# A change to a kernel

A Trainium2 kernel in raw Bass. Each change is traced through the code before it is run; then its result is given, and at the end why.

## The inputs

From the reference program:

~~~python
kernel_name = 'mk_vit_tower_postln_d2_tok_img1024_r4_d89858'
~~~

The reference program's inputs, by name, type and shape:

~~~text
x: float32 [16, 96, 96, 3]
L0_tok_W_proj: float32 [256, 768]
L0_tok_b_proj: float32 [256]
L0_tok_pos_emb: float32 [36, 256]
L0_attn_Wk: float32 [256, 256]
L0_attn_Wq: float32 [256, 256]
L0_attn_Wv: float32 [256, 256]
L0_attn_Wu: float32 [256, 256]
L0_attn_kln_w: float32 [16]
L0_attn_kln_b: float32 [16]
L0_attn_qln_w: float32 [16]
L0_attn_qln_b: float32 [16]
L0_ffn_cn_w1: float32 [256, 256]
L0_ffn_cn_b1: float32 [256]
L0_ffn_cn_w2: float32 [256, 128]
L0_ffn_cn_b2: float32 [128]
L0_ffn_cn_w3: float32 [128, 64]
L0_ffn_cn_b3: float32 [64]
L0_ffn_cn_w4: float32 [64, 1]
L0_ffn_cn_b4: float32 [1]
L0_ffn_gc_w1: float32 [256, 128]
L0_ffn_gc_b1: float32 [128]
L0_ffn_gc_w2: float32 [128, 64]
L0_ffn_gc_b2: float32 [64]
L0_ffn_gc_w3: float32 [64, 1]
L0_ffn_gc_b3: float32 [1]
L0_ffn_adaptive_range: float32 [1]
L1_attn_Wq: float32 [256, 256]
L1_attn_bq: float32 [256]
L1_attn_Wk: float32 [256, 256]
L1_attn_bk: float32 [256]
L1_attn_Wv: float32 [256, 256]
L1_attn_bv: float32 [256]
L1_attn_Wo: float32 [256, 256]
L1_attn_bo: float32 [256]
L1_ffn_Wr: float32 [256, 64]
L1_ffn_br: float32 [64]
L1_ffn_Wup: float32 [64, 256, 64]
L1_ffn_bup: float32 [64, 64]
L1_ffn_Wgate: float32 [64, 256, 64]
L1_ffn_bgate: float32 [64, 64]
L1_ffn_Wdown: float32 [64, 64, 256]
L1_ffn_bdown: float32 [64, 256]
~~~

## The kernel

This version passes the check below. Parts that the changes do not touch are left out, as marked.

~~~python
from contextlib import ExitStack
import numpy as np
import concourse.bass as bass
from concourse import mybir
F32 = mybir.dt.float32
F32R = mybir.dt.float32r
ALU = mybir.AluOpType
ACT = mybir.ActivationFunctionType
AX = mybir.AxisListType
P = 128
B, SEQ, E = 16, 36, 256
NT = B * SEQ
HALF = NT // 2
EC = E // P
KD = 768 // P
HEADS, HD = 16, 16
HPC = P // HD
QP = 64
PAIRS = B // 2
TRI = 3
NTRI = 6
TT, TTN = 96, 6
NX, XH = 64, 64
XP = NX // 2
GROUP = 64
NG = NT // GROUP
BUDGET = NG * 16
EPS = 1e-5
NEG = -1e30
CYCLES = 3
WU = 2 * XP
WS = 4
AHEAD = 3
TURN = {"scores": 2, "shift": 15, "sums": 17, "groups": 17, "selected": 26, "counts": 28, "total": 31}
FB = 6
CST = {}
def _constants():
    parts = []
    at = 0
    def put(name, a):
        nonlocal at
        full = np.zeros((P, a.shape[1]), np.float32)
        full[:a.shape[0]] = a
        CST[name] = (at, a.shape[1])
        parts.append(full)
        at += a.shape[1]
    p = np.arange(P)
    same_head = (p[:, None] // HD == p[None, :] // HD).astype(np.float32)
    put("ident", np.eye(P, dtype=np.float32))
    put("center", np.eye(P, dtype=np.float32) - same_head / HD)
    put("head_mean", same_head / HD)
    put("all_mean", np.full((P, P), 1.0 / E, np.float32))
    put("ones", np.ones((P, P), np.float32))
    put("same_half", (p[:, None] // NX == p[None, :] // NX).astype(np.float32))
    put("same_expert", (p[:, None] % NX == p[None, :] % NX).astype(np.float32))
    put("to_both", (p[:, None] == p[None, :] % NX).astype(np.float32))
    put("to_second", ((p[:, None] + NX) == p[None, :]).astype(np.float32))
    h = np.arange(E) // HD
    put("v_mask", (h[None, :] % TRI == (np.arange(TRI * SEQ) // SEQ)[:, None]).astype(np.float32))
    q = p % QP
    causal = np.where((np.arange(SEQ)[None, :] > q[:, None]) & (q[:, None] < SEQ), NEG, 0.0)
    put("causal", causal.astype(np.float32))
    put("head_of", (p[:, None] // HD == np.arange(HPC)[None, :]).astype(np.float32))
    put("sign", np.where(p < 64, 1.0, -1.0).astype(np.float32)[:, None])
    put("minus_sign", np.where(p < 64, -1.0, 1.0).astype(np.float32)[:, None])
    put("eps", np.full((P, 1), EPS, np.float32))
    half = HD // 2
    inv = (np.float32(1.0) / np.float32(10000.0) ** (np.arange(0, HD, 2, dtype=np.float32) / np.float32(HD))).astype(np.float32)
    ang = (np.arange(SEQ, dtype=np.float32)[None, :] * inv[:, None]).astype(np.float32)
    put("cos", np.cos(ang)[p % half])
    put("sin", np.sin(ang)[p % half] * np.where(p % HD < half, -1.0, 1.0)[:, None].astype(np.float32))
    put("before", (np.arange(NX)[None, :] < np.arange(NX)[:, None]).astype(np.float32))
    return np.concatenate(parts, axis=1)
CONST = _constants()
PAR = ["kln_w", "kln_b", "qln_w", "qln_b", "b_proj", "b_proj1", "cn_b1", "cn_b11", "cn_b2", "cn_b3", "cn_b4",
       "gc_b1", "gc_b2", "gc_b3", "ar", "bq", "bq1", "bk", "bk1", "bv", "bv1", "bo", "bo1"]
PCOL = {n: i for i, n in enumerate(PAR)}
NPAR = len(PAR)
SHUFFLE = [p - 8 if p % 16 >= 8 else p + 8 for p in range(32)]
def build(nc, d, out):
    ctx = ExitStack()
    with ctx:
        def sb(name, shape, dt=F32):
            return ctx.enter_context(nc.sbuf_tensor(name, shape, dt))
        def sem(name):
            return ctx.enter_context(nc.semaphore(name))
        ps = ctx.enter_context(nc.psum_tensor("ps", [P, 8, 512], F32))
        big_at = -(-nc.sbuf_base // 32) * 32
        big = sb("big", [P, EC * HPC * NT])
        tmp = sb("tmp", [P, 4224])
# ... lines 91 to 109 left out
        xc = sb("xc", [P, EC, NT])
        qt = sb("qt", [P, EC, NT + QP])
        kc = res
        def part(area, at, *shape, rows=P):
            n = int(np.prod(shape))
            flat = area[0:rows, at:at + n]
            if len(shape) == 1:
                return flat
            axes = "abcd"[:len(shape)]
            return flat.rearrange(f"p ({' '.join(axes)}) -> p {' '.join(axes)}",
                                  **{x: k for x, k in zip(axes[1:], shape[1:])})
# ... lines 121 to 146 left out
        gth = sb("gth", [P, B])
        gco = sb("gco", [P, 2])
        cg = sb("cg", [P, B])
        nk = NG - 1
        lg = part(tmp, 0, TTN, NX, rows=TT)
        sc = part(tmp, 384, TTN // 2, 2, NX, rows=TT)
        se = part(tmp, 768, HALF)
        wk = part(tmp, 1056, HALF)
        srt = part(tmp, 1344, HALF)
        junk = part(tmp, 1632, NT)
        junk2 = part(tmp, 2208, NT, rows=NX)
        cum = part(tmp, 2208, HALF)
        ine = part(tmp, 2496, HALF)
        mask = part(tmp, 2784, HALF)
        msc = part(tmp, 3072, HALF)
        rden = part(tmp, 3360, HALF)
        ma = cx[0:NX, 0, :]
        mb = cx[0:NX, 1, :]
        dg = kc[0:NX, 0, :].rearrange("p (g e) -> p g e", e=NX)
        gall = kc[0:NX, 1, :]
        eq = part(big, 0, nk, HALF)
        gt = part(big, nk * HALF, nk, HALF)
        lm = sb("lm", [TT, TTN])
        ls = sb("ls", [TT, TTN])
        lr = sb("lr", [TT, TTN])
        st = sb("st", [NX, 2 * NG])
        st2 = sb("st2", [P, 2 * NG])
        rank = sb("rank", [NX, 2 * NG])
        sel = sb("sel", [NX, NG])
        dsel = sb("dsel", [NX, NG])
        dsel2 = sb("dsel2", [P, NG])
        cnt = sb("cnt", [P, 2 * nk])
        base = sb("base", [P, nk])
        fs_dram = nc.dram_tensor("fs_dram", (NX, NT), F32, kind="Internal").ap()
        fb = part(tmp, 0, FB, NT)
        fst = sb("fst", [P, HALF])
        uu = qt[:].rearrange("p c n -> p (c n)")[:, 0:2 * NT].rearrange("p (s n) -> p s n", s=2)
        vv = hb
        hw = hb
        before = xc[0:NX].rearrange("p c n -> p (c n)")[:, 0:2 * NT - NX]
        parts = nc.alloc_sbuf_tensor_at("parts", [P, 2 * EC * NT + WS * 2 * E], F32R, offset=big_at + 4 * 2 * nk * HALF)
        x_hi = parts[:, 0:EC * NT].rearrange("p (c n) -> p c n", c=EC)
        x_lo = parts[:, EC * NT:2 * EC * NT].rearrange("p (c n) -> p c n", c=EC)
        h_parts = parts[:, 0:2 * 2 * NT].rearrange("p (s part n) -> p s part n", s=2, part=2)
        w_parts = parts[:, 2 * EC * NT:].rearrange("p (s part n) -> p s part n", s=WS, part=2)
        ofin = part(big, 0, TTN, E, rows=TT)
        bn = sb("bn", [TT, TTN, 6])
        ag = sb("ag", [TT, TTN, 2])
        sdf = sb("sdf", [TT, TTN])
        rsf = sb("rsf", [TT, TTN])
        def C(name, rows=P):
            a, n = CST[name]
            return cst[0:rows, a:a + n]
        def par_col(name, rows=P):
            return par[0:rows, PCOL[name]:PCOL[name] + 1]
        ident = C("ident")
# ... lines 203 to 272 left out
        s_se_ready = sem("s_se_ready")
        s_srt_ready = sem("s_srt_ready")
        s_sh_psum = sem("s_sh_psum")
        s_m_ready = sem("s_m_ready")
        s_st_ready = sem("s_st_ready")
        s_st_psum = sem("s_st_psum")
        s_dg_ready = sem("s_dg_ready")
        s_g_psum = sem("s_g_psum")
        s_d_ready = sem("s_d_ready")
        s_d_psum = sem("s_d_psum")
        s_cnt_ready = sem("s_cnt_ready")
        s_cnt_psum = sem("s_cnt_psum")
        s_mk_ready = sem("s_mk_ready")
        s_sum_psum = sem("s_sum_psum")
        s_fs_ready = sem("s_fs_ready")
        s_ug_psum = sem("s_ug_psum")
        s_ug_ready = sem("s_ug_ready")
        s_hh_ready = sem("s_hh_ready")
        s_xhi_ready = sem("s_xhi_ready")
# ... lines 292 to 303 left out
        s_dve_n = sem("s_dve_n")
        s_act_n = sem("s_act_n")
        s_pool_n = sem("s_pool_n")
# ... lines 307 to 309 left out
        def hs_(half):
            return slice(half * HALF, (half + 1) * HALF)
        def split(ap):
            return ap.rearrange("p (b t) -> p b t", t=SEQ)
        @block.sync
        def _(sp):
# ... lines 316 to 338 left out
            for p in range(XP):
                if p >= FB:
                    sp.wait_ge(s_hw_ready, p - FB + 1)
                for j in range(2):
                    sp.dma_start(fb[XH * j:XH * j + XH, p % FB, :],
                                 fs_dram[2 * p + j:2 * p + j + 1, :].to_broadcast([XH, NT])).then_inc(s_fb_ld[p % FB], 16)
            for i in range(TTN):
                sp.wait_ge(s_out_ready, i + 1)
# ... lines 347 to 355 left out
        def layer_in(layer):
            return ha if layer == 0 else hb
        def pass_io(cy):
            return [(hb, res), (res, xc), (xc, res)][cy]
        @block.tensor
        def _(pe):
            def proj(w, x, bank, half_first=True):
                for half in range(2):
                    for c in range(EC):
                        for k in range(EC):
                            ins = pe.matmul(ps[:, bank + 2 * c + half, 0:HALF], w[:, k, c * P:(c + 1) * P],
                                            x[:, k, hs_(half)], start=(k == 0), stop=(k == EC - 1))
                return ins
# ... lines 369 to 397 left out
            def attention(layer):
# ... lines 399 to 419 left out
                pe.wait_ge(s_ld_a0v, 16)
                def scores(n, i):
                    if i >= 2:
                        pe.wait_ge(s_s_read if layer == 0 else s_sub_ready, n - 1)
                    for j in range(2):
                        b = 2 * i + j
                        for c in range(EC):
                            ins = pe.matmul(ps[QP * j:QP * j + QP, 2 * (i % 2) + c, 0:HPC * SEQ],
                                            qt[:, c, b * SEQ:b * SEQ + QP], kb[:, c, :, b * SEQ:(b + 1) * SEQ],
                                            start=True, stop=True)
                    ins.then_inc(s_s_psum, 1)
                def values(n, i):
                    if n:
                        pe.wait_ge(s_vm_ready, n)
                    for j in range(2):
                        pe.wait_ge(s_xr_ready, 2 * n + j + 1)
                        for k in range(EC):
                            ins = pe.matmul(ps[0:TRI * SEQ, 6, j * E:(j + 1) * E], xr[:, j, k, :], w[:, 2, k, :],
                                            start=(k == 0), stop=(k == EC - 1))
                    ins.then_inc(s_v_psum, 1)
# ... lines 440 to 453 left out
                def weigh(n):
                    pe.wait_ge(s_turned, n + layer + 1)
                    pe.wait_ge(s_vm_ready, n + 1)
                    if n:
                        pe.wait_ge(s_o_ready, n)
                    for j in range(2):
                        for t in range(NTRI):
                            a, b_ = TRI * HD * t, min(TRI * HD * (t + 1), E)
                            ins = pe.matmul(ps[QP * j:QP * j + QP, 7, a:b_], pt[:, n % 2, t, QP * j:QP * j + QP],
                                            vm[:, n % 2, j, a:b_], start=True, stop=True)
                    ins.then_inc(s_o_psum, 1)
# ... lines 465 to 484 left out
            pe.wait_ge(s_g1r, 1)
            pe.matmul(ps[0:64, 3, 336:336 + B], gw2, gg1[:], start=True, stop=True).then_inc(s_g2p, 1)
            pe.wait_ge(s_g2r, 1)
            pe.matmul(ps[:, 3, 352:352 + B], gw3, gg2[:], start=True, stop=True).then_inc(s_g3p, 1)
            pe.wait_ge(s_ld_cn, 16)
            pe.wait_ge(s_g3r, 1)
# ... lines 491 to 521 left out
            def route(step):
                if step == "scores":
                    pe.wait_ge(s_sc_ready, 1)
                    for i in range(TTN // 2):
                        ins = pe.transpose(ps[:, 3, i * TT:(i + 1) * TT],
                                           sc[:, i, :, :].rearrange("p h e -> p (h e)"), ident[0:TT, 0:TT])
                    ins.then_inc(s_tr_psum, 1)
                elif step == "shift":
                    pe.wait_ge(s_srt_ready, 1)
                    pe.matmul(ps[0:NX, 2, 0:HALF], ident[:, NX:P], srt[:], start=True, stop=True).then_inc(s_sh_psum, 1)
                elif step == "sums":
                    pe.wait_ge(s_st_ready, 1)
                    pe.matmul(ps[:, 1, 0:2 * NG], both, st[:], start=True, stop=True).then_inc(s_st_psum, 1)
                elif step == "groups":
                    pe.wait_ge(s_dg_ready, 1)
                    for j, bank in enumerate((0, 2)):
                        pe.matmul(ps[0:NX, bank, 0:HALF], C("ones", NX)[:, 0:NX],
                                  dg[:].rearrange("p g e -> p (g e)")[:, hs_(j)], start=True, stop=True)\
                          .then_inc(s_g_psum, 1)
                elif step == "selected":
                    pe.wait_ge(s_d_ready, 1)
                    pe.matmul(ps[:, 0, 0:NG], both, dsel[:], start=True, stop=True).then_inc(s_d_psum, 1)
                elif step == "counts":
                    pe.wait_ge(s_cnt_ready, nk)
                    pe.matmul(ps[:, 2, 0:nk], C("same_expert"), cnt[:, 0:nk], start=True, stop=False)
                    pe.matmul(ps[:, 2, 0:nk], C("to_second"), cnt[:, nk:2 * nk], start=False, stop=True)\
                      .then_inc(s_cnt_psum, 1)
                elif step == "total":
                    pe.wait_ge(s_mk_ready, 1)
                    pe.matmul(ps[:, 3, 0:HALF], C("same_half"), msc[:], start=True, stop=True).then_inc(s_sum_psum, 1)
            pe.wait_ge(s_ld_wr, 32)
            pe.wait_ge(s_x_ready, 6)
            for i in range(TTN):
                for k in range(EC):
                    ins = pe.matmul(ps[0:TT, 3, i * NX:(i + 1) * NX], ha[:, k, i * TT:(i + 1) * TT], wr[:, k, :],
                                    start=(k == 0), stop=(k == EC - 1))
            ins.then_inc(s_lg_psum, 1)
            pe.wait_ge(s_xhi_ready, 1)
            pe.wait_ge(s_xlo_ready, 1)
            for u in range(WU):
                if u % 2 == 0:
                    for step, turn_ in TURN.items():
                        if turn_ == u // 2:
                            route(step)
                pe.wait_ge(s_whi_ready, u + 1)
                pe.wait_ge(s_wlo_ready, u + 1)
                if u >= 2:
                    pe.wait_ge(s_ug_ready, u - 1)
                for half in range(2):
                    for k in range(EC):
                        for w_part, x_part in ((0, x_hi), (0, x_lo), (1, x_hi)):
                            ins = pe.matmul(ps[:, 4 + 2 * (u % 2) + half, 0:HALF],
                                            w_parts[:, u % WS, w_part, k * P:(k + 1) * P], x_part[:, k, hs_(half)],
                                            start=(k == 0 and w_part == 0 and x_part is x_hi),
                                            stop=(k == EC - 1 and w_part == 1))
                ins.then_inc(s_ug_psum, 1)
            for step, turn_ in TURN.items():
                if turn_ >= XP:
                    route(step)
            pe.wait_ge(s_fs_ready, 1)
            for p in range(XP):
                pe.wait_ge(s_whi_ready, WU + p + 1)
                pe.wait_ge(s_wlo_ready, WU + p + 1)
                pe.wait_ge(s_hhi_ready, p + 1)
                pe.wait_ge(s_hlo_ready, p + 1)
                for half in range(2):
                    for c in range(EC):
                        for w_part, h_part in ((0, 0), (0, 1), (1, 0)):
                            ins = pe.matmul(ps[:, 2 * c + half, 0:HALF],
                                            w_parts[:, (WU + p) % WS, w_part, c * P:(c + 1) * P],
                                            h_parts[:, p % 2, h_part, hs_(half)],
                                            start=(p == 0 and w_part == 0 and h_part == 0), stop=False)
# ... lines 594 to 608 left out
        def _(act):
# ... lines 610 to 612 left out
            for m in range(2):
                act.wait_ge(s_w_psum, m + 1)
                act.activation(wkc[:, m].rearrange("p c n -> p (c n)"), ps[:, 4 + m, :], ACT.Copy)\
                   .then_inc(s_w_ready, 1)
            def bank4(first, half=None):
                return ps[:, first:first + 4, 0:HALF].rearrange("p (c h) n -> p c h n", c=EC)
            def halves(x):
                return x[:, :, 0:NT].rearrange("p c (h n) -> p c h n", h=2)
            def norm(n):
                for half in range(2):
                    act.wait_ge(s_xc_ready, 2 * n + half + 1)
                    act.activation(sq[:, :, hs_(half)], xc[:, :, hs_(half)], ACT.Square).then_inc(s_sqn_ready, 1)
                for half in range(2):
                    act.wait_ge(s_var_psum, 2 * n + half + 1)
                    act.activation(sd[:, 0, hs_(half)], ps[:, 6 + half, 0:HALF], ACT.Sqrt, bias=C("eps"))\
                       .then_inc(s_sdn_ready, 1)
            def attention(layer):
                if layer == 0:
                    act.wait_ge(s_kcopy, 1)
                    act.activation(sq, kc[:], ACT.Square).then_inc(s_sq_k, 1)
                    act.wait_ge(s_kcopy, 2)
                    act.activation(sd, cx[:], ACT.Square).then_inc(s_sq_q, 1)
# ... lines 635 to 647 left out
                def exps(n):
                    act.wait_ge(s_sub_ready, n + 1)
                    if n >= 2:
                        act.wait_ge(s_turn_psum, n - 1 + layer)
                        act.wait_ge(s_rs_done, n - 1)
                    act.activation(psb[:, n % 2, 0:HEADS, :], ssb[:, n % 2], ACT.Exp, scale=0.25)\
                       .then_inc(s_p_ready, 1)
# ... lines 655 to 710 left out
            def split_weights(u):
                if u >= WS:
                    if u - WS < WU:
                        act.wait_ge(s_ug_psum, u - WS + 1)
                    else:
                        act.wait_ge(s_y_psum, u - WS - WU + 1)
                w_ = w_in[:, u].rearrange("p c n -> p (c n)") if u < WU else wdown[:, u - WU]
                act.activation(w_parts[:, u % WS, 0], w_, ACT.Copy).then_inc(s_whi_ready, 1)
# ... lines 719 to 739 left out
            for p in range(XP):
# ... lines 741 to 743 left out
                else:
                    act.wait_ge(s_ug_psum, WU)
                act.activation(h_parts[:, p % 2, 0], hw[:, p % 2], ACT.Copy).then_inc(s_hhi_ready, 1)
                if p + AHEAD < XP:
# ... lines 748 to 751 left out
        def _(pool):
            for j in range(2):
                pool.memset(psb[:, j, HEADS:NTRI * TRI, :], 0.0).then_inc(s_pool_n, 1)
            for layer in range(2):
                x = layer_in(layer)
                if layer == 0:
                    pool.wait_ge(s_h0_ready, 4)
                else:
                    pool.wait_ge(s_x_ready, 4)
                for i in range(PAIRS):
                    if layer or i:
                        pool.wait_ge(s_v_psum, PAIRS * layer + i)
                    for j in range(2):
                        b = 2 * i + j
                        rep = x[:, :, b * SEQ:(b + 1) * SEQ].unsqueeze(2).to_broadcast([P, EC, TRI, SEQ])
                        pool.tensor_copy(xr[:, j].rearrange("p k (r t) -> p k r t", r=TRI), rep).then_inc(s_xr_ready, 1)
            pool.wait_ge(s_ld_cst, 16)
            pool.wait_ge(s_x_ready, 6)
            last = NT - NX
            pool.memset(before[:, 0:last], 1.0).then_inc(s_pool_n, 1)
            pool.tensor_copy(before[:, last:NT], C("before", NX)).then_inc(s_pool_n, 1)
            pool.memset(before[:, NT:NT + last], 0.0).then_inc(s_pool_n, 1)
            def split_weights(u):
                pool.wait_ge(s_whi_ready, u + 1)
                w_ = w_in[:, u].rearrange("p c n -> p (c n)") if u < WU else wdown[:, u - WU]
                pool.tensor_tensor(w_parts[:, u % WS, 1], w_, w_parts[:, u % WS, 0].bitcast(F32), ALU.subtract)\
                    .then_inc(s_wlo_ready, 1)
            for u in range(AHEAD):
                split_weights(u)
            for u in range(WU):
                split_weights(u + AHEAD)
                if u % 2:
                    p = u // 2
                    pool.wait_ge(s_ug_ready, u + 1)
                    pool.tensor_tensor(hh[:, p], uu[:, p % 2], vv[:, p % 2], ALU.mult).then_inc(s_hh_ready, 1)
            for p in range(XP - AHEAD):
                split_weights(WU + p + AHEAD)
        @block.vector
        def _(v):
            marked = [0]
            def mark(ins):
                marked[0] += 1
                return ins.then_inc(s_dve_n, 1)
            def chain(ins):
                mark(ins)
                v.wait_ge(s_dve_n, marked[0])
            v.wait_ge(s_ld_par, 16)
            v.wait_ge(s_ld_cst, 16)
            v.wait_ge(s_ld_pos, 16)
            v.wait_ge(s_pool_n, 2)
            chain(v.tensor_scalar(gco[:, 0:1], par_col("cn_b4"), 0.5, None, ALU.mult))
            v.tensor_scalar(gco[:, 1:2], par_col("gc_b3"), 0.5, None, ALU.mult).then_inc(s_pool_ready, 1)
            for c in range(EC):
                mark(v.tensor_scalar(posb[:, c], posb[:, c], par_col("b_proj1" if c else "b_proj"), None, ALU.add))
            v.wait_ge(s_dve_n, marked[0])
            v.wait_ge(s_tok_psum, 1)
            for c in range(EC):
# ... lines 809 to 812 left out
            def halves(x):
                return x[:, :, 0:NT].rearrange("p c (h n) -> p c h n", h=2)
            def norm(n, dst):
                for half in range(2):
                    v.wait_ge(s_mean_psum, 2 * n + half + 1)
# ... lines 818 to 829 left out
            def attention(layer):
# ... lines 831 to 857 left out
                else:
                    cosb = C("cos").unsqueeze(1).to_broadcast([P, EC * B, SEQ])
                    sinb = C("sin").unsqueeze(1).to_broadcast([P, EC * B, SEQ])
                    def blocks(x):
                        return x[:, :, 0:NT].rearrange("p c (b t) -> p (c b) t", t=SEQ) if x is not qt else None
# ... lines 863 to 871 left out
                    v.wait_ge(s_qb_ready, 2)
                    v.wait_ge(s_dve_n, marked[0])
                    chain(v.stream_shuffle(rs[:], cx[:], SHUFFLE))
                    mark(v.tensor_tensor(blocks(rs), blocks(rs), sinb, ALU.mult))
                    chain(v.tensor_tensor(blocks(cx), blocks(cx), cosb, ALU.mult))
                    v.tensor_tensor(qt[:, :, 0:NT], cx[:], rs[:], ALU.add).then_inc(s_qk_ready, 1)
                n0 = PAIRS * layer
                def spread(a):
                    return a.unsqueeze(2).to_broadcast([P, HEADS, SEQ])
                def keep_values(n):
                    v.wait_ge(s_v_psum, n + 1)
                    if n >= 2:
                        v.wait_ge(s_o_psum, n - 1)
                    v.tensor_tensor(vm[:, n % 2], ps[0:TRI * SEQ, 6, :].rearrange("p (j e) -> p j e", j=2),
                                    C("v_mask", TRI * SEQ).unsqueeze(1).to_broadcast([TRI * SEQ, 2, E]), ALU.mult)\
                     .then_inc(s_vm_ready, 1)
                def shift(n, i):
                    a = n % 2
                    pss = ps[:, 2 * a:2 * a + 2, 0:HPC * SEQ].rearrange("p c (h t) -> p c h t", t=SEQ)
# ... lines 891 to 894 left out
                    if layer == 0:
                        causal = C("causal").unsqueeze(1).unsqueeze(1).to_broadcast([P, EC, HPC, SEQ])
                        v.tensor_tensor(sh, pss, causal, ALU.add).then_inc(s_s_read, 1)
                        v.wait_ge(s_s_read, n + 1)
                        chain(v.tensor_reduce(mx[:, a], ssb[:, a], AX.X, ALU.max))
                        v.tensor_tensor(ssb[:, a], ssb[:, a], spread(mx[:, a]), ALU.subtract).then_inc(s_sub_ready, 1)
                    else:
                        mv = mx[:, a].rearrange("p (c h) -> p c h", c=EC)
                        chain(v.tensor_reduce(mv, pss, AX.X, ALU.max))
                        v.tensor_tensor(sh, pss, mv.unsqueeze(3).to_broadcast([P, EC, HPC, SEQ]), ALU.subtract)\
                         .then_inc(s_sub_ready, 1)
                def sums(n):
                    a = n % 2
                    v.wait_ge(s_p_ready, n + 1)
                    v.tensor_reduce(sm[:, a], psb[:, a, 0:HEADS, :], AX.X, ALU.add).then_inc(s_rs_done, 1)
                    v.wait_ge(s_rs_done, n + 1)
                    chain(v.reciprocal(rc[:, a], sm[:, a]))
                def keep_weighed(n):
                    a = n % 2
                    v.wait_ge(s_o_psum, n + 1)
                    if n >= 2:
                        v.wait_ge(s_turn_psum, n + layer)
                    v.tensor_tensor(osb[:, a].rearrange("p (h d) -> p h d", d=HD),
                                    ps[:, 7, 0:E].rearrange("p (h d) -> p h d", d=HD),
                                    rc[:, a].unsqueeze(2).to_broadcast([P, HEADS, HD]), ALU.mult)\
                     .then_inc(s_o_ready, 1)
# ... lines 921 to 973 left out
            v.wait_ge(s_xhi_ready, 1)
            v.tensor_tensor(x_lo, ha[:], x_hi.bitcast(F32), ALU.subtract).then_inc(s_xlo_ready, 1)
            v.wait_ge(s_lg_psum, 1)
            v.wait_ge(s_ld_wr, 32)
            chain(v.tensor_tensor(lg[:], ps[0:TT, 3, 0:TTN * NX].rearrange("p (i e) -> p i e", e=NX),
                                  br[:].unsqueeze(1).to_broadcast([TT, TTN, NX]), ALU.add))
            chain(v.tensor_reduce(lm[:], lg[:], AX.X, ALU.max))
            v.tensor_tensor(lg[:], lg[:], lm[:].unsqueeze(2).to_broadcast([TT, TTN, NX]), ALU.subtract)\
             .then_inc(s_lg_sub, 1)
            v.wait_ge(s_lg_exp, 1)
            chain(v.tensor_reduce(ls[:].rearrange("p (i h) -> p i h", h=2), sc[:], AX.X, ALU.add))
            chain(v.reciprocal(lr[:], ls[:]))
            flat = sc[:].rearrange("p i h e -> p (i h) e")
            v.tensor_tensor(flat, flat, lr[:].unsqueeze(2).to_broadcast([TT, TTN, NX]), ALU.mult)\
             .then_inc(s_sc_ready, 1)
            v.wait_ge(s_tr_psum, 1)
            mark(v.tensor_copy(wk[:], ps[:, 3, 0:HALF]))
            v.tensor_copy(se[:], ps[:, 3, 0:HALF]).then_inc(s_se_ready, 1)
            v.wait_ge(s_dve_n, marked[0])
            for k in range(HALF // 8):
                ins = v.max(srt[:, 8 * k:8 * k + 8], wk[:])
                if k == HALF // 8 - 1:
                    ins.then_inc(s_srt_ready, 1)
                    v.wait_ge(s_srt_ready, 1)
                else:
                    chain(ins)
                    chain(v.match_replace(wk[:], srt[:, 8 * k:8 * k + 8], wk[:], -1.0))
            mark(v.tensor_copy(ma[:, 0:HALF], srt[0:NX, :]))
            v.wait_ge(s_sh_psum, 1)
            ins = v.tensor_copy(ma[:, HALF:NT][:, ::-1], ps[0:NX, 2, 0:HALF])
            ins.then_inc(s_m_ready, 1)
            v.wait_ge(s_m_ready, 1)
            v.wait_ge(s_dve_n, marked[0])
            top = NT - GROUP
            mark(v.tensor_tensor(mb[:, top:NT], ma[:, 0:GROUP], ma[:, top:NT], ALU.max))
            chain(v.tensor_tensor(ma[:, 0:GROUP], ma[:, 0:GROUP], ma[:, top:NT], ALU.min))
            src, dst = ma, mb
            for m in (256, 128, 64):
                a = src[:, 0:512].rearrange("p (n two m) -> p n two m", two=2, m=m)
                b_ = dst[:, 0:512].rearrange("p (n two m) -> p n two m", two=2, m=m)
                mark(v.tensor_tensor(b_[:, :, 0, :], a[:, :, 0, :], a[:, :, 1, :], ALU.min))
                chain(v.tensor_tensor(b_[:, :, 1, :], a[:, :, 0, :], a[:, :, 1, :], ALU.max))
                src, dst = dst, src
            blocks_ = src[:].rearrange("p (g n) -> p g n", n=GROUP)
            mark(v.tensor_reduce(st[:, 0:NG][:, ::-1], blocks_, AX.X, ALU.add))
            ins = v.tensor_reduce(st[:, NG:2 * NG][:, ::-1], blocks_, AX.X, ALU.min)
            ins.then_inc(s_st_ready, 1)
            v.wait_ge(s_dve_n, marked[0])
            v.tensor_tensor(dg[:], ident[0:NX, 0:NX].unsqueeze(1).to_broadcast([NX, NG, NX]),
                            st[:, 0:NG].unsqueeze(2).to_broadcast([NX, NG, NX]), ALU.mult).then_inc(s_dg_ready, 1)
            v.wait_ge(s_st_psum, 1)
            mark(v.tensor_copy(st2[:], ps[:, 1, 0:2 * NG]))
            for j in range(2):
                v.wait_ge(s_g_psum, j + 1)
                mark(v.tensor_copy(gall[:, hs_(j)], ps[0:NX, 2 * j, 0:HALF]))
            v.wait_ge(s_dve_n, marked[0])
            v.wait_ge(s_pool_n, 5)
            for g in range(NG):
                mark(v.tensor_scalar(junk[0:NX, :], gall[:], st[:, g:g + 1], None, ALU.is_gt, ALU.add,
                                         accum_out=rank[:, g:g + 1]))
                earlier = before[:, NT - NX - NX * g:2 * NT - NX - NX * g]
                chain(v.scalar_tensor_tensor(junk2, gall[:], st[:, g:g + 1], earlier, ALU.is_equal, ALU.mult,
                                             accum_out=rank[:, NG + g:NG + g + 1]))
            chain(v.tensor_tensor(sel[:], rank[:, 0:NG], rank[:, NG:2 * NG], ALU.add))
            chain(v.tensor_scalar(sel[:], sel[:], float(BUDGET), None, ALU.is_lt))
            mark(v.tensor_copy(dsel[:, NG - 1:NG], sel[:, NG - 1:NG]))
            ins = v.tensor_tensor(dsel[:, 0:NG - 1], sel[:, 0:NG - 1], sel[:, 1:NG], ALU.subtract)
            ins.then_inc(s_d_ready, 1)
            for k in range(nk):
                mark(v.tensor_scalar(gt[:, k], se[:], st2[:, NG + k:NG + k + 1], None, ALU.is_gt, ALU.add,
                                         accum_out=cnt[:, k:k + 1]))
                v.tensor_scalar(eq[:, k], se[:], st2[:, NG + k:NG + k + 1], None, ALU.is_equal, ALU.add,
                                accum_out=cnt[:, nk + k:nk + k + 1]).then_inc(s_cnt_ready, 1)
            v.wait_ge(s_d_psum, 1)
            mark(v.tensor_copy(dsel2[:], ps[:, 0, 0:NG]))
            v.wait_ge(s_cnt_psum, 1)
            mark(v.tensor_copy(base[:], ps[:, 2, 0:nk]))
            v.wait_ge(s_dve_n, marked[0])
            mark(v.tensor_scalar(mask[:], se[:], 0.0, dsel2[:, nk:nk + 1], ALU.mult, ALU.add))
            for k in range(nk):
                chain(v.tensor_tensor_scan(cum[:], eq[:, k], C("ones")[:, 0:1].to_broadcast([P, HALF]), base[:, k:k + 1],
                                           ALU.add, ALU.mult))
                mark(v.scalar_tensor_tensor(mask[:], gt[:, k], dsel2[:, k:k + 1], mask[:], ALU.mult, ALU.add))
                chain(v.scalar_tensor_tensor(ine[:], cum[:], float(GROUP * (k + 1)), eq[:, k], ALU.is_le, ALU.mult))
                chain(v.scalar_tensor_tensor(mask[:], ine[:], dsel2[:, k:k + 1], mask[:], ALU.mult, ALU.add))
            v.tensor_tensor(msc[:], mask[:], se[:], ALU.mult).then_inc(s_mk_ready, 1)
            v.wait_ge(s_sum_psum, 1)
            chain(v.tensor_scalar(rden[:], ps[:, 3, 0:HALF], 1e-6, None, ALU.add))
            chain(v.reciprocal(rden[:], rden[:]))
            v.wait_ge(s_mk_ready, 1)
            v.tensor_tensor(fst[:], msc[:], rden[:], ALU.mult).then_inc(s_fs_ready, 1)
            for p in range(XP + 1):
                if p < XP:
                    v.wait_ge(s_hh_ready, p + 1 if p else XP)
                    v.wait_ge(s_fb_ld[p % FB], 32 * (p // FB + 1))
                    if p >= 2:
                        v.wait_ge(s_hlo_ready, p - 1)
                    v.tensor_tensor(hw[:, p % 2], hh[:, p], fb[:, p % FB], ALU.mult).then_inc(s_hw_ready, 1)
                if p >= 1:
                    q = p - 1
                    v.wait_ge(s_hhi_ready, q + 1)
                    v.tensor_tensor(h_parts[:, q % 2, 1], hw[:, q % 2], h_parts[:, q % 2, 0].bitcast(F32), ALU.subtract)\
                     .then_inc(s_hlo_ready, 1)
            v.wait_ge(s_y_psum, XP + 1)
            for c in range(EC):
                ins = v.tensor_tensor(res[:, c].rearrange("p (h n) -> p h n", h=2), ps[:, 2 * c:2 * c + 2, 0:HALF],
# ... lines 1080 to 1087 left out
            for i in range(TTN):
                v.tensor_scalar(ofin[:, i], ps[0:TT, 4 + i // 2, (i % 2) * E:(i % 2 + 1) * E], ag[:, i, 0:1],
                                rsf[:, i:i + 1], ALU.subtract, ALU.mult).then_inc(s_out_ready, 1)
def _layout(a):
    def chunks(w):
        return np.ascontiguousarray(w.reshape(-1, P, w.shape[1]).transpose(1, 0, 2))
    x = a["x"].reshape(B, 6, 16, 6, 16, 3).transpose(2, 4, 5, 0, 1, 3).reshape(768, NT)
    cols = {
        "kln_w": np.tile(a["L0_attn_kln_w"], HPC), "kln_b": np.tile(a["L0_attn_kln_b"], HPC),
        "qln_w": np.tile(a["L0_attn_qln_w"], HPC), "qln_b": np.tile(a["L0_attn_qln_b"], HPC),
        "b_proj": a["L0_tok_b_proj"], "cn_b1": a["L0_ffn_cn_b1"], "cn_b2": a["L0_ffn_cn_b2"],
        "cn_b3": a["L0_ffn_cn_b3"], "cn_b4": np.tile(a["L0_ffn_cn_b4"], P), "gc_b1": a["L0_ffn_gc_b1"],
        "gc_b2": a["L0_ffn_gc_b2"], "gc_b3": np.tile(a["L0_ffn_gc_b3"], P), "ar": np.tile(a["L0_ffn_adaptive_range"], P),
# ... lines 1101 to 1103 left out
    for name, v in cols.items():
        for c in range(-(-len(v) // P)):
            part = v[c * P:(c + 1) * P]
            par[:len(part), PCOL[name + ("1" if c else "")]] = part
    def top(w, rows=P):
        full = np.zeros((rows, w.shape[1]), np.float32)
        full[:w.shape[0]] = w
        return full
    cw = np.concatenate([chunks(a["L0_ffn_cn_w1"]).reshape(P, -1), chunks(a["L0_ffn_cn_w2"]).reshape(P, -1),
                         a["L0_ffn_cn_w3"], top(np.tile(a["L0_ffn_cn_w4"], (1, P)))], axis=1)
    gw = np.concatenate([chunks(a["L0_ffn_gc_w1"]).reshape(P, -1), a["L0_ffn_gc_w2"],
                         top(np.tile(a["L0_ffn_gc_w3"], (1, P)))], axis=1)
    def experts_in(w):
        return w.reshape(XP, 2, EC, P, XH).transpose(3, 0, 2, 1, 4).reshape(P, XP, E)
    return {
# ... lines 1119 to 1123 left out
        "cw": cw, "gw": gw, "wr": chunks(a["L1_ffn_Wr"]), "br": np.tile(a["L1_ffn_br"][None, :], (TT, 1)),
        "bdown": np.tile(a["L1_ffn_bdown"], (2, 1)), "bup": a["L1_ffn_bup"].reshape(XP, P).T,
# ... lines 1126 to 1129 left out
def kernel(**inputs):
    import concourse.bacc as _bacc
    from concourse.bass_utils import run_bass_kernel_spmd as _run
    arrays = {k: np.ascontiguousarray(v) for k, v in _layout({k: np.asarray(v) for k, v in inputs.items()}).items()}
    nc = _bacc.Bacc("TRN2", target_bir_lowering=False, num_devices=1)
    d = {k: nc.dram_tensor(k + "_in", v.shape, F32, kind="ExternalInput").ap() for k, v in arrays.items()}
    out = nc.dram_tensor("out", (NT, E), F32, kind="ExternalOutput").ap()
    build(nc, d, out)
    r = _run(nc, [{k + "_in": v for k, v in arrays.items()}], core_ids=[0])
    return r.results[0]["out"].reshape(B, SEQ, E)
~~~

## The check

Each version is built for the chip and then run in the instruction-level simulator with its race detector on. The run must end, and the outputs must be finite and agree with the reference within bounds. A version can fail by a data race, a semaphore race, a deadlock, NaN or inf, wrong values, a read of memory that it has not written, or a refusal by the build. The simulator fills memory that was never written with NaN and refuses most reads of bytes that still belong to an earlier tile.

## Change 1, to the kernel above

~~~diff
--- before.py
+++ after.py
@@ -24,6 +24,7 @@
 XP = NX // 2
 GROUP = 64
 NG = NT // GROUP
+NGH = (NG + 1) // 2
 BUDGET = NG * 16
 EPS = 1e-5
 NEG = -1e30
@@ -31,7 +32,7 @@
 WU = 2 * XP
 WS = 4
 AHEAD = 3
-TURN = {"scores": 2, "shift": 15, "sums": 17, "groups": 17, "selected": 26, "counts": 28, "total": 31}
+TURN = {"scores": 8, "shift": 42, "sums": 48, "groups": 50, "selected": 70, "counts": 78, "total": 96}
 FB = 6
 CST = {}
 def _constants():
@@ -69,7 +70,7 @@
     ang = (np.arange(SEQ, dtype=np.float32)[None, :] * inv[:, None]).astype(np.float32)
     put("cos", np.cos(ang)[p % half])
     put("sin", np.sin(ang)[p % half] * np.where(p % HD < half, -1.0, 1.0)[:, None].astype(np.float32))
-    put("before", (np.arange(NX)[None, :] < np.arange(NX)[:, None]).astype(np.float32))
+    put("before", (np.arange(NX)[None, :] < (p % NX)[:, None]).astype(np.float32))
     return np.concatenate(parts, axis=1)
 CONST = _constants()
 PAR = ["kln_w", "kln_b", "qln_w", "qln_b", "b_proj", "b_proj1", "cn_b1", "cn_b11", "cn_b2", "cn_b3", "cn_b4",
@@ -153,17 +154,18 @@
         se = part(tmp, 768, HALF)
         wk = part(tmp, 1056, HALF)
         srt = part(tmp, 1344, HALF)
+        alt = part(tmp, 3648, HALF)
         junk = part(tmp, 1632, NT)
-        junk2 = part(tmp, 2208, NT, rows=NX)
-        cum = part(tmp, 2208, HALF)
-        ine = part(tmp, 2496, HALF)
+        junk2 = part(tmp, 2208, NT)
+        cum = part(tmp, 1632, 2, HALF)
+        ine = part(tmp, 2208, 2, HALF)
         mask = part(tmp, 2784, HALF)
         msc = part(tmp, 3072, HALF)
         rden = part(tmp, 3360, HALF)
         ma = cx[0:NX, 0, :]
         mb = cx[0:NX, 1, :]
         dg = kc[0:NX, 0, :].rearrange("p (g e) -> p g e", e=NX)
-        gall = kc[0:NX, 1, :]
+        mask2 = kc[:, 1, 0:HALF]
         eq = part(big, 0, nk, HALF)
         gt = part(big, nk * HALF, nk, HALF)
         lm = sb("lm", [TT, TTN])
@@ -171,10 +173,11 @@
         lr = sb("lr", [TT, TTN])
         st = sb("st", [NX, 2 * NG])
         st2 = sb("st2", [P, 2 * NG])
-        rank = sb("rank", [NX, 2 * NG])
-        sel = sb("sel", [NX, NG])
-        dsel = sb("dsel", [NX, NG])
-        dsel2 = sb("dsel2", [P, NG])
+        st3 = sb("st3", [P, NGH])
+        rank = sb("rank", [P, 2 * NGH])
+        sel = sb("sel", [P, NG])
+        sel2 = sb("sel2", [P, NG])
+        dsel = sb("dsel", [P, NG])
         cnt = sb("cnt", [P, 2 * nk])
         base = sb("base", [P, nk])
         fs_dram = nc.dram_tensor("fs_dram", (NX, NT), F32, kind="Internal").ap()
@@ -183,7 +186,7 @@
         uu = qt[:].rearrange("p c n -> p (c n)")[:, 0:2 * NT].rearrange("p (s n) -> p s n", s=2)
         vv = hb
         hw = hb
-        before = xc[0:NX].rearrange("p c n -> p (c n)")[:, 0:2 * NT - NX]
+        before = xc[:].rearrange("p c n -> p (c n)")[:, 0:2 * NT - NX]
         parts = nc.alloc_sbuf_tensor_at("parts", [P, 2 * EC * NT + WS * 2 * E], F32R, offset=big_at + 4 * 2 * nk * HALF)
         x_hi = parts[:, 0:EC * NT].rearrange("p (c n) -> p c n", c=EC)
         x_lo = parts[:, EC * NT:2 * EC * NT].rearrange("p (c n) -> p c n", c=EC)
@@ -279,6 +282,7 @@
         s_dg_ready = sem("s_dg_ready")
         s_g_psum = sem("s_g_psum")
         s_d_ready = sem("s_d_ready")
+        s_rank_ready = sem("s_rank_ready")
         s_d_psum = sem("s_d_psum")
         s_cnt_ready = sem("s_cnt_ready")
         s_cnt_psum = sem("s_cnt_psum")
@@ -535,12 +539,12 @@
                 elif step == "groups":
                     pe.wait_ge(s_dg_ready, 1)
                     for j, bank in enumerate((0, 2)):
-                        pe.matmul(ps[0:NX, bank, 0:HALF], C("ones", NX)[:, 0:NX],
+                        pe.matmul(ps[:, bank, 0:HALF], C("ones", NX),
                                   dg[:].rearrange("p g e -> p (g e)")[:, hs_(j)], start=True, stop=True)\
                           .then_inc(s_g_psum, 1)
                 elif step == "selected":
-                    pe.wait_ge(s_d_ready, 1)
-                    pe.matmul(ps[:, 0, 0:NG], both, dsel[:], start=True, stop=True).then_inc(s_d_psum, 1)
+                    pe.wait_ge(s_d_ready, 2)
+                    pe.matmul(ps[:, 1, 0:NG], C("same_expert"), sel[:], start=True, stop=True).then_inc(s_d_psum, 1)
                 elif step == "counts":
                     pe.wait_ge(s_cnt_ready, nk)
                     pe.matmul(ps[:, 2, 0:nk], C("same_expert"), cnt[:, 0:nk], start=True, stop=False)
@@ -559,15 +563,14 @@
             pe.wait_ge(s_xhi_ready, 1)
             pe.wait_ge(s_xlo_ready, 1)
             for u in range(WU):
-                if u % 2 == 0:
-                    for step, turn_ in TURN.items():
-                        if turn_ == u // 2:
-                            route(step)
                 pe.wait_ge(s_whi_ready, u + 1)
                 pe.wait_ge(s_wlo_ready, u + 1)
                 if u >= 2:
                     pe.wait_ge(s_ug_ready, u - 1)
                 for half in range(2):
+                    for step, at in TURN.items():
+                        if at == 2 * u + half:
+                            route(step)
                     for k in range(EC):
                         for w_part, x_part in ((0, x_hi), (0, x_lo), (1, x_hi)):
                             ins = pe.matmul(ps[:, 4 + 2 * (u % 2) + half, 0:HALF],
@@ -575,8 +578,8 @@
                                             start=(k == 0 and w_part == 0 and x_part is x_hi),
                                             stop=(k == EC - 1 and w_part == 1))
                 ins.then_inc(s_ug_psum, 1)
-            for step, turn_ in TURN.items():
-                if turn_ >= XP:
+            for step, at in TURN.items():
+                if at >= 2 * WU:
                     route(step)
             pe.wait_ge(s_fs_ready, 1)
             for p in range(XP):
@@ -767,10 +770,14 @@
                         pool.tensor_copy(xr[:, j].rearrange("p k (r t) -> p k r t", r=TRI), rep).then_inc(s_xr_ready, 1)
             pool.wait_ge(s_ld_cst, 16)
             pool.wait_ge(s_x_ready, 6)
-            last = NT - NX
-            pool.memset(before[:, 0:last], 1.0).then_inc(s_pool_n, 1)
-            pool.tensor_copy(before[:, last:NT], C("before", NX)).then_inc(s_pool_n, 1)
-            pool.memset(before[:, NT:NT + last], 0.0).then_inc(s_pool_n, 1)
+            pool.memset(sel[:], 0.0).then_inc(s_pool_n, 1)
+            for i, (rows, first) in enumerate(((slice(0, NX), 0), (slice(NX, P), NG - NGH))):
+                at = NT - NX + NX * first
+                pool.wait_ge(s_pool_n, 3 + 3 * i)
+                pool.memset(before[rows, 0:at], 1.0).then_inc(s_pool_n, 1)
+                pool.tensor_copy(before[rows, at:at + NX], C("before")[rows, :]).then_inc(s_pool_n, 1)
+                pool.memset(before[rows, at + NX:2 * NT - NX], 0.0).then_inc(s_pool_n, 1)
+            pool.wait_ge(s_pool_n, 9)
             def split_weights(u):
                 pool.wait_ge(s_whi_ready, u + 1)
                 w_ = w_in[:, u].rearrange("p c n -> p (c n)") if u < WU else wdown[:, u - WU]
@@ -990,17 +997,39 @@
             mark(v.tensor_copy(wk[:], ps[:, 3, 0:HALF]))
             v.tensor_copy(se[:], ps[:, 3, 0:HALF]).then_inc(s_se_ready, 1)
             v.wait_ge(s_dve_n, marked[0])
-            for k in range(HALF // 8):
-                ins = v.max(srt[:, 8 * k:8 * k + 8], wk[:])
-                if k == HALF // 8 - 1:
+            quarter = HALF // 2
+            up_, down_ = wk[:, 0:quarter], wk[:, quarter:HALF]
+            back = srt[:, ::-1]
+            for k in range(quarter // 8):
+                for q_, s_ in ((up_, srt), (down_, back)):
+                    v.wait_ge(s_dve_n, marked[0] - 1)
+                    mark(v.max(s_[:, 8 * k:8 * k + 8], q_))
+                if k < quarter // 8 - 1:
+                    for q_, s_ in ((up_, srt), (down_, back)):
+                        v.wait_ge(s_dve_n, marked[0] - 1)
+                        mark(v.match_replace(q_, s_[:, 8 * k:8 * k + 8], q_, -1.0))
+            v.wait_ge(s_dve_n, marked[0])
+            far = 256
+            near = HALF - far
+            mark(v.tensor_tensor(alt[:, far:HALF], srt[:, 0:near], srt[:, far:HALF], ALU.max))
+            chain(v.tensor_tensor(srt[:, 0:near], srt[:, 0:near], srt[:, far:HALF], ALU.min))
+            src, dst = srt, alt
+            for m in (128, 64, 32, 16, 8, 4, 2, 1):
+                n = far if m >= near else HALF
+                a = src[:, 0:n].rearrange("p (n two m) -> p n two m", two=2, m=m)
+                b_ = dst[:, 0:n].rearrange("p (n two m) -> p n two m", two=2, m=m)
+                mark(v.tensor_tensor(b_[:, :, 0, :], a[:, :, 0, :], a[:, :, 1, :], ALU.min))
+                ins = v.tensor_tensor(b_[:, :, 1, :], a[:, :, 0, :], a[:, :, 1, :], ALU.max)
+                if m == 1:
                     ins.then_inc(s_srt_ready, 1)
                     v.wait_ge(s_srt_ready, 1)
+                    v.wait_ge(s_dve_n, marked[0])
                 else:
                     chain(ins)
-                    chain(v.match_replace(wk[:], srt[:, 8 * k:8 * k + 8], wk[:], -1.0))
-            mark(v.tensor_copy(ma[:, 0:HALF], srt[0:NX, :]))
+                src, dst = dst, src
+            mark(v.tensor_copy(ma[:, 0:HALF][:, ::-1], srt[0:NX, :]))
             v.wait_ge(s_sh_psum, 1)
-            ins = v.tensor_copy(ma[:, HALF:NT][:, ::-1], ps[0:NX, 2, 0:HALF])
+            ins = v.tensor_copy(ma[:, HALF:NT], ps[0:NX, 2, 0:HALF])
             ins.then_inc(s_m_ready, 1)
             v.wait_ge(s_m_ready, 1)
             v.wait_ge(s_dve_n, marked[0])
@@ -1023,39 +1052,57 @@
                             st[:, 0:NG].unsqueeze(2).to_broadcast([NX, NG, NX]), ALU.mult).then_inc(s_dg_ready, 1)
             v.wait_ge(s_st_psum, 1)
             mark(v.tensor_copy(st2[:], ps[:, 1, 0:2 * NG]))
-            for j in range(2):
-                v.wait_ge(s_g_psum, j + 1)
-                mark(v.tensor_copy(gall[:, hs_(j)], ps[0:NX, 2 * j, 0:HALF]))
+            mark(v.tensor_copy(st3[0:NX, :], ps[0:NX, 1, 0:NGH]))
+            mark(v.tensor_copy(st3[NX:P, :], ps[NX:P, 1, NG - NGH:NG]))
             v.wait_ge(s_dve_n, marked[0])
-            v.wait_ge(s_pool_n, 5)
-            for g in range(NG):
-                mark(v.tensor_scalar(junk[0:NX, :], gall[:], st[:, g:g + 1], None, ALU.is_gt, ALU.add,
-                                         accum_out=rank[:, g:g + 1]))
-                earlier = before[:, NT - NX - NX * g:2 * NT - NX - NX * g]
-                chain(v.scalar_tensor_tensor(junk2, gall[:], st[:, g:g + 1], earlier, ALU.is_equal, ALU.mult,
-                                             accum_out=rank[:, NG + g:NG + g + 1]))
-            chain(v.tensor_tensor(sel[:], rank[:, 0:NG], rank[:, NG:2 * NG], ALU.add))
-            chain(v.tensor_scalar(sel[:], sel[:], float(BUDGET), None, ALU.is_lt))
-            mark(v.tensor_copy(dsel[:, NG - 1:NG], sel[:, NG - 1:NG]))
-            ins = v.tensor_tensor(dsel[:, 0:NG - 1], sel[:, 0:NG - 1], sel[:, 1:NG], ALU.subtract)
-            ins.then_inc(s_d_ready, 1)
+            v.wait_ge(s_g_psum, 2)
+            v.wait_ge(s_pool_n, 9)
+            gall = ps[:, 0:3:2, 0:HALF]
+            for g in range(NGH):
+                v.tensor_scalar(junk[:].rearrange("p (j n) -> p j n", j=2), gall, st3[:, g:g + 1], None,
+                                ALU.is_gt, ALU.add, accum_out=rank[:, g:g + 1]).then_inc(s_rank_ready, 1)
+                at = NT - NX - NX * g
+                earlier = before[:, at:at + NT].rearrange("p (j n) -> p j n", j=2)
+                if g:
+                    v.wait_ge(s_dve_n, marked[0])
+                mark(v.scalar_tensor_tensor(junk2[:].rearrange("p (j n) -> p j n", j=2), gall, st3[:, g:g + 1], earlier,
+                                            ALU.is_equal, ALU.mult, accum_out=rank[:, NGH + g:NGH + g + 1]))
+                v.wait_ge(s_rank_ready, g + 1)
+            v.wait_ge(s_dve_n, marked[0])
+            chain(v.tensor_tensor(rank[:, 0:NGH], rank[:, 0:NGH], rank[:, NGH:2 * NGH], ALU.add))
+            v.tensor_scalar(sel[0:NX, 0:NGH], rank[0:NX, 0:NGH], float(BUDGET), None, ALU.is_lt).then_inc(s_d_ready, 1)
+            v.tensor_scalar(sel[NX:P, NGH:NG], rank[NX:P, 2 * NGH - NG:NGH], float(BUDGET), None, ALU.is_lt)\
+             .then_inc(s_d_ready, 1)
             for k in range(nk):
                 mark(v.tensor_scalar(gt[:, k], se[:], st2[:, NG + k:NG + k + 1], None, ALU.is_gt, ALU.add,
                                          accum_out=cnt[:, k:k + 1]))
                 v.tensor_scalar(eq[:, k], se[:], st2[:, NG + k:NG + k + 1], None, ALU.is_equal, ALU.add,
                                 accum_out=cnt[:, nk + k:nk + k + 1]).then_inc(s_cnt_ready, 1)
             v.wait_ge(s_d_psum, 1)
-            mark(v.tensor_copy(dsel2[:], ps[:, 0, 0:NG]))
+            mark(v.tensor_copy(sel2[:], ps[:, 1, 0:NG]))
             v.wait_ge(s_cnt_psum, 1)
             mark(v.tensor_copy(base[:], ps[:, 2, 0:nk]))
             v.wait_ge(s_dve_n, marked[0])
-            mark(v.tensor_scalar(mask[:], se[:], 0.0, dsel2[:, nk:nk + 1], ALU.mult, ALU.add))
-            for k in range(nk):
-                chain(v.tensor_tensor_scan(cum[:], eq[:, k], C("ones")[:, 0:1].to_broadcast([P, HALF]), base[:, k:k + 1],
-                                           ALU.add, ALU.mult))
-                mark(v.scalar_tensor_tensor(mask[:], gt[:, k], dsel2[:, k:k + 1], mask[:], ALU.mult, ALU.add))
-                chain(v.scalar_tensor_tensor(ine[:], cum[:], float(GROUP * (k + 1)), eq[:, k], ALU.is_le, ALU.mult))
-                chain(v.scalar_tensor_tensor(mask[:], ine[:], dsel2[:, k:k + 1], mask[:], ALU.mult, ALU.add))
+            mark(v.tensor_tensor(dsel[:, 0:nk], sel2[:, 0:nk], sel2[:, 1:NG], ALU.subtract))
+            mark(v.tensor_scalar(mask[:], se[:], 0.0, sel2[:, nk:NG], ALU.mult, ALU.add))
+            mark(v.tensor_scalar(mask2[:], se[:], 0.0, None, ALU.mult))
+            v.wait_ge(s_dve_n, marked[0])
+            for k in range(nk + 1):
+                if k < nk:
+                    v.wait_ge(s_dve_n, marked[0] - 1)
+                    mark(v.tensor_tensor_scan(cum[:, k % 2], eq[:, k], C("ones")[:, 0:1].to_broadcast([P, HALF]),
+                                              base[:, k:k + 1], ALU.add, ALU.mult))
+                if k >= 1:
+                    v.wait_ge(s_dve_n, marked[0] - (1 if k < nk else 0))
+                    mark(v.scalar_tensor_tensor(mask2[:], ine[:, (k - 1) % 2], dsel[:, k - 1:k], mask2[:], ALU.mult, ALU.add))
+                if k < nk:
+                    v.wait_ge(s_dve_n, marked[0] - 1)
+                    mark(v.scalar_tensor_tensor(mask[:], gt[:, k], dsel[:, k:k + 1], mask[:], ALU.mult, ALU.add))
+                    v.wait_ge(s_dve_n, marked[0] - 1)
+                    mark(v.scalar_tensor_tensor(ine[:, k % 2], cum[:, k % 2], float(GROUP * (k + 1)), eq[:, k],
+                                                ALU.is_le, ALU.mult))
+            v.wait_ge(s_dve_n, marked[0])
+            chain(v.tensor_tensor(mask[:], mask[:], mask2[:], ALU.add))
             v.tensor_tensor(msc[:], mask[:], se[:], ALU.mult).then_inc(s_mk_ready, 1)
             v.wait_ge(s_sum_psum, 1)
             chain(v.tensor_scalar(rden[:], ps[:, 3, 0:HALF], 1e-6, None, ALU.add))
~~~

### Trace

1. Hunks in order, with NT=576, HALF=288, NG=9, NGH=5, nk=8, NX=64, WU=64.
 - `TURN` is renumbered in half-units.
 - Constant "before" now fills rows 64..127 too.
 - `alt` is new at tmp 3648. `junk2` widens to 128 rows. `cum` and `ine` become pairs at 1632 and 2208. `mask2` takes kc chunk 1, and the `gall` copy goes.
 - `st3`, `sel2` and a 128-row `rank`/`sel` are new, `dsel2` goes, and `before` covers all xc rows.
 - `s_rank_ready` is added.
 - PE: "groups" writes 128 rows of banks 0 and 2, "selected" writes bank 1, and route calls move into the half loop.
 - Pool: memset of `sel`, and six writes of `before`.
 - Vector: a two-run sort with merge, ranking straight from PSUM, and a pipelined mask loop.

2. Space and overlap. `alt` ends at 3936 of 4224. `junk` is 1632..2208 and `junk2` 2208..2784; `cum` and `ine` reuse those ranges, and `mask` starts at 2784. New separate tensors are a few dozen bytes per partition. Whether a left-out view lies at tmp 3648 or in rows 64..127 of xc or res is not printed. The full-row uses of xc and res in `pass_io` belong to the earlier layer, and Pool waits `s_x_ready, 6` before writing xc.

3. PE turns. All values are even, so each route runs at half 0: scores u=4, shift 21, sums 24, groups 25, selected 35, counts 39, total 48. Each runs once; none is ≥128. Can a route sit inside an open accumulation? It precedes the `k` loop of its half, and it uses banks 0..3 while the projections use 4..7, so no group is split.
 Deadlock? Before route, PE now also waits for weights u+1 and `s_ug_ready, u - 1`. In the printed lines these need Act and Pool, and `split_weights(4)` needs only `s_ug_psum` 1. Vector's chain for each step needs earlier routes, `s_lg_exp` and `s_pool_n, 9`; none needs a later projection. Act's main loop is left out. No cycle is visible.

4. Pool counts. Two psb memsets give 2, and `sel` gives 3. At i=0 it waits 3, then makes three writes to 6; i=1 waits 6 and reaches 9; then it waits 9. Each wait needs every increment issued so far, so it has one meaning. Vector's own wait rises from 5 to 9, which matches the count and covers both `sel` and `before`.
 Contents: rows 0..63 have at=512: ones to 512, the triangle to 576, zeros to 1088. Rows 64..127 have first=4, at=768: triangle 768..832, zeros to 1088. All 1088 columns are written.

5. Sort, first stage. Let M be the marks after the `wk` copy, fully waited. k=0: max up is M+1, max down is M+2; replace up waits M+1, replace down waits M+2. These become M+3 and M+4. k=1: max up waits M+3, which is replace up. Every dependent is two instructions back, and the wait leaves just one outstanding. Could the outstanding one supply the count instead? The Trainium skill's PSUM page states that the VectorE queue is strict FIFO, and all increments come from that one engine, so the count identifies instructions. k=17 makes no replace, and a full wait follows. 144 = 18·8, so all is covered.
 `back` writes positions 287 down to 144 in descending order, so `srt` is descending then ascending. Reversed output views already serve `tensor_copy` and `tensor_reduce` here; for `max` and `match_replace` the Trainium skill does not say that a negative step is barred. That is a small residual risk.

6. Merge of 288. The pair stage at distance 256 puts maxima in alt[256:288] and minima in srt[0:32]; this is a 512 valley padded with infinity. Does the second instruction overwrite srt[0:32] while the first reads it? It follows on the same engine, and its write streams behind; the later existing `mb`/`ma` pair does the same thing under the same engine, and the DRAIN description on the VectorE page says the next op starts when the pipe empties, which covers write-after-read.
 Then m=128 writes alt[0:256], 64 srt, 32 alt. At m=16, n becomes 288 and src is alt, which holds both alt[0:256] and the maxima at 256..287. Then 16→srt, 8→alt, 4→srt, 2→alt, 1→srt. The parity works, and 288 divides by 32. The upper 32 need only 16..1, since larger distances would pair with infinity.
 `srt` is ascending. `ma[0:288]` is written reversed (descending) and `ma[288:576]` ascending: the old valley shape. At m=1 the min precedes the incrementing max in the FIFO, so `s_srt_ready` covers both for PE.

7. Ranking. "groups": lhsT ones [64,128], moving [64,288], output 128 rows: legal. `gall = ps[:, 0:3:2, 0:HALF]` is one PSUM input; `earlier` and `st3` are SBUF, so the one-PSUM-tensor rule holds.
 `st3` rows 64..127 take columns 4..8. For g: index 512−64g+c is below 512 when c<64g (lower rows), and below 768 when c<64(4+g) (upper rows). Ends: g=0 reads 512..1088, g=4 reads 256..832, in bounds.
 Ordering: g=0 issues the tensor_scalar, the marked product, then waits rank 1. At g=1 the new `junk` write follows rank 1, and the `junk2` write follows the dve wait. After g=4 both counts are complete before the add.

8. Selection. sel[0:64,0:5] holds groups 0..4. sel[64:128,5:9] comes from rank columns 1..4, which are groups 5..8. Other cells are zero from Pool. "same_expert" sums both rows, giving all nine groups on all partitions. PE waits 2 on `s_d_ready`, both increments issued. Bank 1 was read into `st2` and `st3` and waited before that; bank 2 for "counts" needs `s_cnt_ready` 8, after all `gall` reads.

9. Mask loop. `dsel` = sel2[k]−sel2[k+1], mask starts at sel2[8], mask2 at zero; all waited.
 k=0: scan, mask, ine. k=1: scan waits mask(0); mask2 waits ine(0); mask(1) waits scan(1), so mask(0) is done; ine(1) waits mask2, so cum[1] is ready. k=2: the scan overwrites cum[0], whose reader ine(0) finished; ine(2) overwrites ine[0], whose reader mask2 of 0 finished. k=8: full wait, mask2 takes ine[1]. Then a full wait and the sum. Algebra equals the old mask.

10. Weighing. No fault found; arithmetic, counts and banks agree. The riskiest new access is the direct reading of banks 0 and 2 during ranking against "counts" and "selected", closed by `pe.wait_ge(s_cnt_ready, nk)` and the move to bank 1. Remaining doubt is in left-out aliases and the reversed `max` output. The forecast is a pass.

Verdict before the run: it passes the check (chance of passing: 86 in 100).

### Result

The version passed the check.

## Why change 1 passed

A near version failed with a data race:

~~~text
RaceCondition: Single-core race (core 0)
READ(tmp) without proper synchronization with prior op WRITE(tmp) which is DVE instruction #402, but this READ is only synchronized with DVE instructions through #401.
Prior Instruction I-4383 : DVE TensorScalarPtr wait:S[s_dve_n]>=260 out=[dt.float32@tmp_set+2496:[[4224, 128], [1, 288]]] in=[dt.float32@tmp_set+1920:[[4224, 128], [1, 288]], 512, dt.float32@big_set+2016:[[9216, 128], [1, 288]]] op0=AluOpType.is_le reverse0=False op1=AluOpType.mult reverse1=False apply_transpose=False is_tensor_scalar_addr=False is_scalar_tensor_tensor=True is_tensor_tensor_scan=False negate_second_output=False  update:S[s_dve_n]++1
[cut]
~~~

From that version to this one:

~~~diff
--- before.py
+++ after.py
@@ -1094,5 +1094,5 @@
                                               base[:, k:k + 1], ALU.add, ALU.mult))
                 if k >= 1:
-                    v.wait_ge(s_dve_n, marked[0] - 1)
+                    v.wait_ge(s_dve_n, marked[0] - (1 if k < nk else 0))
                     mark(v.scalar_tensor_tensor(mask2[:], ine[:, (k - 1) % 2], dsel[:, k - 1:k], mask2[:], ALU.mult, ALU.add))
                 if k < nk:
~~~

The tightest place is the last trip of the mask loop. At k = 0 to 7 the scan is issued first, so for k of 1 or more `marked[0] - 1` reaches back over it to the `ine` write of the trip before. At k = 8 no scan is issued, and that `ine` write is itself the newest mark. `marked[0] - (1 if k < nk else 0)` then subtracts nothing, so the `mask2` update waits for it.

The near version always subtracted 1. Its message names the writer: `tmp_set+2496` is 2208 + 288, hence `ine[:, 1]`, and the scalar 512 is 64·8, hence k = 7. That instruction waits for 260 and sits two marks further on, at 262; the k = 8 wait asked for 261. "synchronized with DVE instructions through #401" is that shortfall against writer #402. The cut message does not print the reader, but it is likely the `mask2` update, the only instruction reading `ine`.

The deciding rule is that a same-engine read after write on VectorE needs a wait covering the writer, or an explicit drain between the two. The message enforces it, and the VectorE page says the DRAIN does not make such a read safe. The near version on a chip was not run.

The trace in hindsight. Step 9 decided it: "k=8: full wait, mask2 takes ine[1]" is the line the near version lacked, and its earlier trips recount correctly. Step 10 placed the greatest risk elsewhere, in the PSUM ranking reads.

One closing is false. Step 6 says the next op "starts when the pipe empties, which covers write-after-read"; the same VectorE page adds that an op not held starts earlier, so that sentence does not close the in-place `srt` write. The run reported no race there, which settles only the checker's view.

Steps 2 and 3 rested partly on left-out lines (aliases, Act's loop). The pass settles those and the reversed `max` output for the build and simulator, not for the chip.

To carry over. When a VectorE loop is pipelined with waits of the form "all marks but the newest", check the draining trip, where a skipped instruction can make the needed writer the newest mark.
